# A change to a kernel

A Trainium2 kernel in raw Bass. Each change is traced through the code before it is run; then its result is given, and at the end why.

## The inputs

From the reference program:

~~~python
kernel_name = 'mk_recurrent_d2_jaxref_r8_1ca995'
~~~

The reference program's inputs, by name, type and shape:

~~~text
L0_attn_x: float32 [16, 256, 128]
L0_attn_W: float32 [128, 128]
L0_attn_b: float32 [128]
L0_ffn_shared_gate: float32 [256, 128]
L0_ffn_shared_up: float32 [256, 128]
L0_ffn_shared_down: float32 [128, 256]
L0_ffn_gate_w: float32 [8, 128, 256]
L0_ffn_up_w: float32 [8, 128, 256]
L0_ffn_down_w: float32 [8, 256, 128]
L0_ffn_router_w: float32 [8, 128]
L0_ffn_routing_bias: float32 [8]
L1_attn_Wqkv: float32 [128, 128]
L1_attn_temp: float32 [16, 1]
L1_attn_Wout: float32 [128, 128]
L1_attn_bout: float32 [128]
L1_ffn_Wp1: float32 [128, 128]
L1_ffn_bp1: float32 [128]
L1_ffn_Wp2: float32 [128, 8]
L1_ffn_bp2: float32 [8]
L1_ffn_W1: float32 [8, 128, 256]
L1_ffn_b1: float32 [8, 256]
L1_ffn_W2: float32 [8, 256, 128]
L1_ffn_b2: float32 [8, 128]
L1_ffn_Wo: float32 [128, 128]
L1_ffn_bo: float32 [128]
~~~

## The kernel

This version passes the check below. Parts that the changes do not touch are left out, as marked.

~~~python
from contextlib import ExitStack
import numpy as np
import concourse.bass as bass
from concourse import mybir
F32 = mybir.dt.float32
BF16 = mybir.dt.bfloat16
I32 = mybir.dt.int32
U32 = mybir.dt.uint32
ALU = mybir.AluOpType
ACT = mybir.ActivationFunctionType
AX = mybir.AxisListType.X
NB = 16
NT = 32
NC = 8
NE = 8
NU = 71
NG = 18
ROW = 130
NOWHERE = 1 << 20
EPS = 1e-5
CA = 3
NTS = (4 * CA, NT - 4 * CA)
SETS = (0, 3, 6, 8)
FULL = 8 * SETS[1] - 7
DONES = (8 * SETS[1] + 7, 8 * SETS[2] + 7, NU)
STRIDE = NT * 128 + 128
SPARE = NU - NT * 2
ROWS = NE * STRIDE + SPARE * 128
WARM = 18
# ... lines 30 to 33 left out
CK = _c
# ... lines 35 to 38 left out
AK = _c
# ... lines 40 to 44 left out
DK = _c
class Tally:
    def __init__(self):
        self.n = 0
    def up(self):
        self.n += 1
        return 1
def bc(ap, shape):
    return ap.unsqueeze(len(shape) - 1).broadcast_to(shape)
def program(nc, D, out):
    with ExitStack() as ctx:
        def sb(name, shape, dt=F32):
            return ctx.enter_context(nc.sbuf_tensor(name, shape, dt))
        def sem(name):
            return ctx.enter_context(nc.semaphore(name))
        X = sb("X", [128, NT, 128])
        XA = sb("XA", [128, NT, ROW])
        XB = sb("XB", [128, NT, ROW])
        XT = sb("XT", [128, NT * 128])
        FT = sb("FT", [128, NT * 128])
        F = sb("F", [128, NT, 137])
        S = sb("S", [128, NT, 128])
        SH = sb("SH", [128, NT, 128])
        C = sb("C", [128, CK])
        WA = sb("WA", [128, AK])
        WB = sb("WB", [128, 768])
        WE = sb("WE", [128, NE * 768])
        WD = sb("WD", [128, DK])
        DI = sb("DI", [128, 64], I32)
        EP = sb("EP", [128, 3, 1024])
        ST = sb("ST", [128, NT, 6])
        MV = sb("MV", [128, NT, 2])
        RS = sb("RS", [128, NT])
        NM = sb("NM", [128, 1])
        SU = sb("SU", [128, NT])
        EPSB = sb("EPSB", [128, 1])
        BFC = sb("BFC", [128, 3, 256], BF16)
        RW = sb("RW", [128, 8, 32])
        RB = sb("RB", [128, 512])
        HT = sb("HT", [128, 2, 128])
        POS = sb("POS", [128, 2, NT], I32)
        NI = sb("NI", [128, 2, 24], I32)
        EU = sb("EU", [128, 2])
        EI = sb("EI", [2, 128], I32)
        CI = sb("CI", [128, 8], I32)
        ONE = sb("ONE", [128, 160])
        XS = sb("XS", [128, 4, 4, ROW])
        XG = sb("XG", [128, 2, 512])
        SPT = sb("SPT", [128, 2, 32])
        YS = sb("YS", [128, 8, 128])
        SM = sb("SM", [128, 6, 16])
        A1 = sb("A1", [128, 3, 8])
        SEL = sb("SEL", [8, 3, 6, 8])
        SELI = sb("SELI", [8, 3, 8], U32)
        HHE = sb("HHE", [128, 3, 256])
        ROWS3 = sb("ROWS3", [128, 128], BF16)
        BR = sb("BR", [128, 128], BF16)
        BF = sb("BF", [8, 128])
        PS = [ctx.enter_context(nc.psum_tensor(f"PS{i}", [128, 512], F32)) for i in range(8)]
        ep_flat = EP[:, :, :].rearrange("p a b -> p (a b)")
        xb_flat = XB[:, :, :].rearrange("p t r -> p (t r)")
        xs_flat = XS[:, :, :, :].rearrange("p a b c -> p (a b c)")
        xg_flat = XG[:, :, :].rearrange("p a b -> p (a b)")
        R8 = xs_flat[:, 0:2048].rearrange("p (a b) -> p a b", a=8)
        ZB = YS[:, :, :].rearrange("p a b -> p (a b)")[:, 0:ROW]
        SGS, HHS = (ep_flat[:, 1536 * i:1536 * i + 1536].rearrange("p (a b) -> p a b", a=3) for i in range(2))
        E, PT = (EP[:, i, :].rearrange("p (k i j) -> p k i j", k=2, i=2) for i in (0, 2))
        WC = XT[:, 2048:4096].rearrange("p (a b) -> p a b", a=4)
        SGE = EP[:, 0, 0:768].rearrange("p (a b) -> p a b", a=3)
        s_flat, sh_flat = (T[:, :, :].rearrange("p t d -> p (t d)") for T in (S, SH))
        YC = xb_flat[:, 0:3072].rearrange("p (t s d) -> p t s d", s=2, d=128)
        WT = FT
        X1T = sh_flat
        WS = [s_flat[:, 0:514], s_flat[:, 514:1028], WB[:, 0:514], xb_flat[:, 3072:3586], xb_flat[:, 3586:4100]]
        W2 = XA[:, 16:32, :].rearrange("p t r -> p (t r)")[:, 0:2048]
        H1 = [T.rearrange("p (f n) -> p f n", f=2) for T in (XT[:, 0:512], XT[:, 512:1024], EP[:, 2, 0:512])]
        PXP = [XT[:, 1024 + 512 * i:1536 + 512 * i].rearrange("p (a b) -> p a b", a=2) for i in range(2)]
        BB = EP[:, 2, 512:1024].rearrange("p (c b i d) -> p c b i d", c=2, b=2, i=1)
        HB = RB[:, :].rearrange("p (b h) -> p b h", h=32)
        LG = C[:, CW["dist"][0]:CW["dist"][1]].rearrange("p (c i h) -> p c i h", c=8, i=4)
        MX = WA[:, 0:64].rearrange("p (c m) -> p c m", c=8)
        N2, RN, DOT, SPI, HM, ATT = (SM[:, i, :] for i in range(6))
        xs = nc.dram_tensor("xs_scratch", [ROWS, ROW], F32, kind="Internal").ap()
        wf = nc.dram_tensor("wf_scratch", [NE, 128, 514], F32, kind="Internal").ap()
        bf = nc.dram_tensor("bf_scratch", [NE, 128], F32, kind="Internal").ap()
        yc = nc.dram_tensor("yc_scratch", [NB * 128 * 4, 128], F32, kind="Internal").ap()
        d_x = [sem(f"d_x{c}") for c in range(8)]
        d_xh = sem("d_x_half")
        d_id, d_wa, d_c, d_di, d_fill, d_dist = (sem("d_" + n) for n in ("id", "wa", "c", "di", "fill", "dist"))
        d_wb, d_we, d_wd, d_out = sem("d_wb"), sem("d_we"), sem("d_wd"), sem("d_out")
        d_disp = [sem(f"d_disp{g}") for g in range(2)]
        d_xs = [sem(f"d_xs{i}") for i in range(4)]
        d_y = [sem(f"d_y{i}") for i in range(8)]
        d_yt = [sem(f"d_yt{c}") for c in range(8)]
        d_ws = [sem(f"d_ws{i}") for i in range(5)]
        d_bb = [sem(f"d_bb{i}") for i in range(2)]
        d_w1, d_w2, d_fz, d_fb = (sem("d_" + n) for n in ("w1", "w2", "fused", "fused_bias"))
        s_zero, s_const, s_xb = sem("empty_row"), sem("constants"), sem("xb_copied")
        s_rows3 = sem("rows3")
        s_vec = sem("vector_steps")
        s_mv, s_xba, s_xa, s_upper, s_cols, s_mask = (sem(n) for n in (
            "moments", "xb_copied_vector", "xa", "upper", "columns", "mask"))
        s_pos, s_places, s_ends, s_experts, s_emax, s_shift, s_su = (sem(n) for n in (
            "positions", "places", "ends", "experts", "scores_max", "shifted", "rowsum_inverse"))
        s_hh, s_wc, s_hhe, s_hm, s_mv1, s_xn, s_attn = (sem(n) for n in (
            "h_shared", "w_chosen", "h_expert", "head_mask", "moments1", "xn", "attention"))
        s_hb, s_ctr, s_pi, s_ot, s_lt, s_neg, s_chosen = (sem(n) for n in (
            "head_weights", "centered", "pi", "attn_out", "sel_logits", "sel_negmax", "chosen"))
        s_t, s_br, s_end, s_xnb = sem("ffn_out"), sem("bias_rows"), sem("end"), sem("xn_biased")
        s_fb, s_fz, p_fz, p_fb = sem("fused_bias"), sem("fused"), sem("pe_fused"), sem("pe_fused_bias")
        s_ya, s_acc, s_gs = sem("results_added"), sem("shared_added"), sem("end_gated")
        s_eu, p_eu = sem("unit_table"), sem("pe_unit_table")
        s_sd, s_xt, s_ft, s_f, s_prob, s_ex, s_s, s_sg, s_sh = (sem(n) for n in (
            "deviation", "xt", "ft", "f", "prob", "exp_scores", "s0", "silu_gate", "shared_out"))
        s_xg, s_sge, s_ys, s_gated, s_sd1, s_xt1, s_n2, s_w, s_a1 = (sem(n) for n in (
            "xg", "silu_expert", "ys", "gated", "deviation1", "xt1", "norm2", "w_kept", "a1"))
        s_selx, s_soft, s_px, s_h1, s_g1 = (sem(n) for n in (
            "sel_exp", "soft", "pi_spread", "h1", "end_silu"))
        p_xt, p_fl, p_f, p_rt, p_sc, p_mt, p_mix, p_g, p_u, p_dn = (sem("pe_" + n) for n in (
            "xt", "features", "f", "ranks", "scores", "max_turned", "mix", "gate", "up", "down"))
        p_xg, p_ge, p_ye, p_x1, p_qkv, p_hd, p_ht, p_a1, p_a2 = (sem("pe_" + n) for n in (
            "xg", "gate_up", "y", "xt1", "qkv", "heads", "heads_turned", "a1", "a2"))
        s_ht, s_hz = sem("heads_copied"), sem("head_weights_zeroed")
        p_sp, p_o1, p_fu, p_fo = (sem("pe_" + n) for n in ("spread", "out1", "ff_up", "ff_out"))
        def c_(n):
            return C[:, CW[n][0]:CW[n][1]]
        def a_(n):
            return WA[:, AW[n][0]:AW[n][1]]
        def d_(n):
            return WD[:, DW[n][0]:DW[n][1]]
        def tile(T, t, n=1):
            return T[:, t * 128:(t + n) * 128]
        def four(T, c):
            return T[:, 4 * c:4 * c + 4, 0:128]
        def results(c, s):
            return YC[:, 4 * (c % 3):4 * (c % 3) + 4, s, :]
        def w2v(b):
            return F[:, 2 * b:2 * b + 2, 0:128]
        def quarters(k):
            return PS[k][:, :].rearrange("p (i d) -> p i d", d=128)
        nu = [min(4, NU - 4 * g) for g in range(NG)]
        def table(engine, row, u, top):
            return nc.values_load_multi_w_load_instructions(
                EI[row:row + 1, u:u + 8], engines=(engine,), min_val=0, max_val=top,
                skip_runtime_bounds_check_because="the unit table holds experts' offsets and rows of the scratch")[1]
        def set_of(c):
            return 0 if c < SETS[1] else 1 if c < SETS[2] else 2
        ident = c_("ident")
        block = ctx.enter_context(nc.Block())
        @block.sync
        def _(e):
            def load_x(c):
                e.dma_start(X[:, 4 * c:4 * c + 4, :].rearrange("p (b i) d -> p b (i d)", b=2),
                            D["x"].rearrange("(c b) (p i) d -> c p b (i d)", b=2, i=2)[c]).then_inc(d_x[c], 16)
            def load_half(b):
                e.dma_start(X[:, 2 * b:2 * b + 2, :].rearrange("p i d -> p (i d)"),
                            D["x"].rearrange("(c b) (p i) d -> c b p (i d)", b=2, i=2)[0, b]).then_inc(d_x[0] if b else d_xh, 16)
            load_half(0)
            e.dma_start(C[:, 0:129], D["consts"][:, 0:129]).then_inc(d_id, 16)
            load_half(1)
            e.dma_start(WB[:, :], D["wb"]).then_inc(d_wb, 16)
            load_x(1)
            e.dma_start(WA[:, :], D["wa"]).then_inc(d_wa, 16)
            load_x(2)
            for c in range(3, 5):
                load_x(c)
            lo = CW["dist"][0]
            e.dma_start(C[:, 129:lo], D["consts"][:, 129:lo]).then_inc(d_c, 16)
            e.dma_start(DI[:, :], D["dest"]).then_inc(d_di, 16)
            for c in range(5, 8):
                load_x(c)
            e.wait_ge(s_zero, 2)
            e.dma_start(xs[NE * STRIDE:ROWS, :].rearrange("(u p) r -> p u r", p=128),
                        ZB[:, :].unsqueeze(1).broadcast_to([128, SPARE, ROW])).then_inc(d_fill, 16)
            e.dma_start(C[:, lo:CK], D["consts"][:, lo:CK]).then_inc(d_dist, 16)
            e.dma_start(WE[:, :], D["we"]).then_inc(d_we, 16)
            e.dma_start(WD[:, :], D["wd"]).then_inc(d_wd, 16)
            row = {}
            def fetch(u):
                g, j = divmod(u, 4)
                if u == 0:
                    e.wait_ge(s_experts, 1)
                    e.wait_ge(d_disp[0], 16 * 2 * NTS[0])
                if u == FULL:
                    e.wait_ge(d_fill, 16 * (NE + 1))
                    e.wait_ge(d_disp[1], 16 * 2 * NTS[1])
                if u >= 16:
                    e.wait_ge(p_xg, g - 3)
                    e.wait_ge(d_y[u % 8], 16 * ((u - 16) // 8 + 1))
                if u % 8 == 0:
                    row[u // 8] = table(mybir.EngineType.SP, 1, u, ROWS - 128)
                e.dma_start(XS[:, g % 4, j, :], xs[bass.ds(row[u // 8][u % 8], 128), :]).then_inc(d_xs[g % 4], 16)
            def collect(c):
                if c in SETS:
                    last = DONES[set_of(c)]
                    for u in range(last - 8, last):
                        e.wait_ge(d_y[u % 8], 16 * (u // 8 + 1))
                if c >= 3:
                    e.wait_ge(s_ya, c - 2)
                e.dma_start(YC[:, 4 * (c % 3):4 * (c % 3) + 4, :, :].rearrange("p (b t) s d -> p b (t s d)", b=2),
                            yc.rearrange("(c b p q) d -> c p b (q d)", c=NC, b=2, q=4)[c]).then_inc(d_yt[c], 16)
            def expert1(b):
                s, g = b % 5, set_of(b // 2)
                i = b - 2 * SETS[g]
                if i == 0:
                    e.wait_ge(s_chosen, g + 1)
                if b == 0:
                    e.wait_ge(d_w1, 16)
                    e.wait_ge(d_fz, 64)
                    e.wait_ge(d_fb, 16)
                    e.wait_ge(p_mix, NB)
                if b >= 5:
                    e.wait_ge(p_fo, b - 4)
                if b >= 4:
                    e.wait_ge(s_xnb, b // 2 - 1)
                v = nc.values_load(SELI[i:i + 1, g, 0:1], engines=(mybir.EngineType.SP,), min_val=0, max_val=7,
                                   skip_runtime_bounds_check_because="the index of the largest of eight")
                e.dma_start(WS[s], wf[bass.ds(v, 1)].rearrange("o p k -> p (o k)")).then_inc(d_ws[s], 16)
                e.dma_start(BB[:, b // 2 % 2, b % 2, 0, :], bf[bass.ds(v, 1), :].broadcast_to([128, 128])).then_inc(d_bb[b // 2 % 2], 16)
            def copy_w1():
                e.dma_start(wf[:, :, 0:258], D["w1"]).then_inc(d_w1, 16)
            def load_w2():
                e.wait_ge(d_disp[1], 16 * 2 * NTS[1])
                e.dma_start(W2, D["w2"]).then_inc(d_w2, 16)
            def store_w2(j):
                e.wait_ge(s_fz, j + 1)
                e.dma_start(wf[2 * j:2 * j + 2, :, 258:514].rearrange("o p k -> p o k"),
                            W2[:, 512 * j:512 * j + 512].rearrange("p (o k) -> p o k", o=2)).then_inc(d_fz, 16)
            def store_b():
                e.wait_ge(s_fb, 1)
                e.dma_start(bf, BF[:, :]).then_inc(d_fb, 16)
            def store(c):
                e.wait_ge(s_end, c + 1)
                e.dma_start(out.rearrange("(c b) (p i) d -> c p b (i d)", b=2, i=2)[c],
                            X[:, 4 * c:4 * c + 4, :].rearrange("p (b i) d -> p b (i d)", b=2)).then_inc(d_out, 16)
            def ends():
                e.wait_ge(s_ends, 1)
                for i in range(NE):
                    end = nc.values_load(CI[0:1, i:i + 1], engines=(mybir.EngineType.SP,), min_val=0, max_val=ROWS - 128,
                                         skip_runtime_bounds_check_because="an expert's last row lies ahead of the next one's first")
                    e.dma_start(xs[bass.ds(end, 128), :], ZB[:, :]).then_inc(d_fill, 16)
            copy_w1()
            fetch(0)
            fetch(1)
            fetch(2)
            fetch(3)
            ends()
            fetch(4)
            fetch(5)
            fetch(6)
            fetch(7)
            fetch(8)
            fetch(9)
            fetch(10)
            fetch(11)
            fetch(12)
            fetch(13)
            fetch(14)
            fetch(15)
            load_w2()
            fetch(16)
            fetch(17)
            fetch(18)
            fetch(19)
            fetch(20)
            fetch(21)
            fetch(22)
            fetch(23)
            fetch(24)
            fetch(25)
            fetch(26)
            fetch(27)
            fetch(28)
            fetch(29)
            fetch(30)
            fetch(31)
            fetch(32)
            fetch(33)
            fetch(34)
            fetch(35)
            fetch(36)
            fetch(37)
            fetch(38)
            fetch(39)
            fetch(40)
            fetch(41)
            fetch(42)
            fetch(43)
            fetch(44)
            collect(0)
            fetch(45)
            fetch(46)
            fetch(47)
            collect(1)
            fetch(48)
            store_w2(0)
            store_b()
            collect(2)
            fetch(49)
            fetch(50)
            fetch(51)
            fetch(52)
            fetch(53)
            fetch(54)
            fetch(55)
            fetch(56)
            fetch(57)
            fetch(58)
            fetch(59)
            fetch(60)
            fetch(61)
            fetch(62)
            fetch(63)
            fetch(64)
            fetch(65)
            fetch(66)
            fetch(67)
            collect(3)
            fetch(68)
            collect(4)
            collect(5)
            fetch(69)
            fetch(70)
            store_w2(1)
            store_w2(2)
            store_w2(3)
            expert1(0)
            expert1(1)
            expert1(2)
            expert1(3)
            expert1(4)
            collect(6)
            collect(7)
            expert1(5)
            expert1(6)
            expert1(7)
            expert1(8)
            expert1(9)
            expert1(10)
            expert1(11)
            expert1(12)
            store(0)
            expert1(13)
            expert1(14)
            expert1(15)
            store(1)
            store(2)
            store(3)
            store(4)
            store(5)
            store(6)
            store(7)
            e.wait_ge(d_out, 16 * NC)
        @block.tensor
        def _(e):
            def warm(n):
                for _ in range(n):
                    e.matmul(PS[6][:, 0:256], BFC[:, 1, 0:128], BFC[:, 1, :], start=True, stop=True)
            def when(free, n):
                if free is not None:
                    e.wait_ge(free, n)
            def turn_first(k, free=None, n=0):
                e.wait_ge(d_id, 16)
                e.wait_ge(s_xa, 1)
                when(free, n)
                for j in range(2):
                    m = e.transpose(PS[k][:, j * 128:(j + 1) * 128], XA[:, j, 0:128], ident)
                m.then_inc(p_xt, 1)
            def turn_in(c, k, free=None, n=0):
                e.wait_ge(s_xa, c + 2)
                when(free, n)
                for j in range(0 if c else 2, 4):
                    m = e.transpose(PS[k][:, j * 128:(j + 1) * 128], XA[:, 4 * c + j, 0:128], ident)
                m.then_inc(p_xt, 1)
            def features(b, k, free=None, n=0):
                e.wait_ge(s_xt, b // 2 + 2 if b else 1)
                if b == 0:
                    e.wait_ge(d_wa, 16)
                when(free, n)
                for i in range(2):
                    m = e.matmul(PS[k][:, i * 137:(i + 1) * 137], tile(XT, 2 * b + i), WA[:, 0:137], start=True, stop=True)
                m.then_inc(p_fl, 1)
            def ranks(g, k, free=None, n=0):
                w = 8 * NTS[g]
                e.wait_ge(s_mask, g + 1)
                if g == 0:
                    e.wait_ge(s_upper, 1)
                when(free, n)
                e.matmul(PS[k][:, 0:w], BFC[:, 0, 0:128], BFC[:, 2, 0:w], start=True, stop=True)
                e.matmul(PS[k][:, 256:256 + w], BFC[:, 1, 0:128], BFC[:, 2, 0:w], start=True, stop=True).then_inc(p_rt, 1)
            def turn_f(c, k, free=None, n=0):
                e.wait_ge(s_f, 2 * c + 2)
                when(free, n)
                for j in range(4):
                    m = e.transpose(PS[k][:, j * 128:(j + 1) * 128], F[:, 4 * c + j, 0:128], ident)
                m.then_inc(p_f, 1)
            def gate(j, k, free=None, n=0):
                c, f = divmod(j, 2)
                if j == 0:
                    e.wait_ge(s_xt, 1)
                    e.wait_ge(d_wb, 16)
                    when(free, n)
                    e.matmul(PS[k][:, 0:256], WB[:, 0:128], tile(XT, 0, 2), start=True, stop=True)
                    e.wait_ge(s_xt, 2)
                    e.matmul(PS[k][:, 256:512], WB[:, 0:128], tile(XT, 2, 2), start=True, stop=True).then_inc(p_g, 1)
                    return
                e.wait_ge(s_xt, c + 2)
                when(free, n)
                e.matmul(PS[k][:, :], WB[:, f * 128:(f + 1) * 128], tile(XT, 4 * c, 4),
                         start=True, stop=True).then_inc(p_g, 1)
            def up(j, k, free=None, n=0):
                c, f = divmod(j, 2)
                when(free, n)
                e.matmul(PS[k][:, :], WB[:, 256 + f * 128:256 + (f + 1) * 128], tile(XT, 4 * c, 4),
                         start=True, stop=True).then_inc(p_u, 1)
            def down(c, k, free=None, n=0):
                e.wait_ge(s_hh, 2 * c + 2)
                when(free, n)
                for t in range(4):
                    for f in range(2):
                        m = e.matmul(PS[k][:, t * 128:(t + 1) * 128], HHS[:, (2 * c + f) % 3, t * 128:(t + 1) * 128],
                                     WB[:, 512 + f * 128:512 + (f + 1) * 128], start=f == 0, stop=f == 1)
                m.then_inc(p_dn, 1)
# ... lines 468 to 491 left out
            def unit_rows(k, free=None, n=0):
                e.wait_ge(s_eu, 1)
                when(free, n)
                e.transpose(PS[k][0:2, 0:128], EU[:, :], ident).then_inc(p_eu, 1)
            def turn_x(g, k, free=None, n=0):
                e.wait_ge(d_xs[g % 4], 64 * (g // 4) + 16 * nu[g])
                when(free, n)
                for j in range(nu[g]):
                    m = e.transpose(PS[k][:, j * 128:(j + 1) * 128], XS[:, g % 4, j, 0:128], ident)
                m.then_inc(p_xg, 1)
# ... lines 502 to 523 left out
            def bias_row(k):
                e.matmul(quarters(k), ROWS3[:, :], BR[:, :].unsqueeze(1).broadcast_to([128, 4, 128]),
                         start=True, stop=False)
            def turn1(c, k, free=None, n=0):
                e.wait_ge(s_xn, c + 1)
                when(free, n)
                for i in range(4):
                    m = e.transpose(PS[k][:, i * 128:(i + 1) * 128], XA[:, 4 * c + i, 0:128], ident)
                m.then_inc(p_x1, 1)
# ... lines 533 to 545 left out
            def turn_h(c, k, free=None, n=0):
                e.wait_ge(s_ht, c + 1)
                when(free, n)
                e.transpose(PS[k][:, 0:128], HT[:, c % 2, :], ident).then_inc(p_ht, 1)
# ... lines 550 to 555 left out
            def choose2(g, k, free=None, n=0):
                nb = 2 * (SETS[g + 1] - SETS[g])
                e.wait_ge(s_a1, g + 1)
                when(free, n)
                e.matmul(PS[k][0:nb, 0:8], A1[:, g, 0:nb], d_("wp2"), start=True, stop=True).then_inc(p_a2, 1)
# ... lines 561 to 588 left out
            def ff_out(b, k, free=None, n=0):
                s, h = b % 5, b % 2
                e.wait_ge(s_h1, b + 1)
                when(free, n)
                for i in range(2):
                    for f in range(2):
                        m = e.matmul(PS[k][:, (2 * h + i) * 128:(2 * h + i + 1) * 128], H1[b % 3][:, f, i * 128:(i + 1) * 128],
                                     WS[s][:, 258 + f * 128:258 + (f + 1) * 128], start=f == 0, stop=f == 1)
                m.then_inc(p_fo, 1)
# ... lines 598 to 606 left out
            def fuse_b(k, free=None, n=0):
                e.wait_ge(d_wd, 16)
                when(free, n)
                e.matmul(PS[k][0:8, 0:128], d_("b2"), d_("wo"), start=True, stop=True).then_inc(p_fb, 1)
# ... lines 611 to 971 left out
            out1(1, 2)
            ff_up(11, 1, s_gs, 1)
            spread(10, 7)
            spread(11, 3, s_w, 7)
# ... lines 976 to 979 left out
            ff_up(12, 5, s_t, 6)
            out1(4, 2, s_gs, 2)
            out1(5, 4)
            spread(12, 1)
            ff_up(13, 0, s_gs, 3)
            spread(13, 3)
            ff_up(14, 6, s_gs, 4)
            spread(14, 5, s_h1, 13)
            ff_out(12, 7)
            spread(15, 2, s_gs, 5)
            ff_up(15, 0, s_h1, 14)
            ff_out(13, 7)
# ... lines 992 to 996 left out
        def _(e):
# ... lines 998 to 1013 left out
            def stats_first():
                e.wait_ge(d_xh, 16)
                moments(0, 2, s_mv)
            def norm_first():
                e.wait_ge(s_sd, 1)
                normalize(0, 2, s_xa)
            def stats0(c):
                e.wait_ge(d_x[c], 16)
                moments(4 * c if c else 2, 4 if c else 2, s_mv)
            def norm0(c):
                e.wait_ge(s_sd, c + 2)
                normalize(4 * c if c else 2, 4 if c else 2, s_xa)
            def copy_b(c):
                e.wait_ge(s_xa, c + 2)
                e.tensor_copy(four(XB, c), four(XA, c)).then_inc(s_xba, 1)
# ... lines 1029 to 1034 left out
            def upper():
                e.wait_ge(d_c, 16)
                e.tensor_copy(BFC[:, 0, 0:128], c_("upper")).then_inc(s_upper, 1)
            def slots():
                e.wait_ge(d_di, 16)
                e.tensor_copy(XA[:, :, 128].bitcast(I32), DI[:, 0:32])
                e.tensor_copy(XB[:, :, 128].bitcast(I32), DI[:, 32:64])
# ... lines 1042 to 1054 left out
            def routing(g):
                n = NTS[g]
                return n, slice(4 * CA * g, 4 * CA * g + n), [R8[:, i, 0:8 * n].rearrange("p (e t) -> p e t", e=NE)
                                                              for i in range(8)]
            def te(ap):
                return ap.rearrange("p e t -> p t e")
# ... lines 1061 to 1063 left out
                def over_e(ap):
                    return ap[:, ts].unsqueeze(1).broadcast_to([128, NE, n])
# ... lines 1066 to 1075 left out
            def best(g):
                e.wait_ge(s_prob, g + 1)
                top(g, 1, m1, i1, 4)
# ... lines 1079 to 1176 left out
            def unit_rows(k):
                e.wait_ge(p_eu, 1)
                e.tensor_copy(EI[:, :], PS[k][0:2, 0:128]).then_inc(s_experts, 1)
            def scores(b, kp):
                k = b % 2
                e.wait_ge(p_sc, b + 1)
                if b == 0:
                    e.wait_ge(d_dist, 16)
                    e.wait_ge(s_hh, 2 * NC)
                elif b >= 2:
                    e.wait_ge(s_ex, b - 1)
# ... lines 1188 to 1193 left out
            def shift(b, k):
                e.wait_ge(p_mt, b + 1)
                e.tensor_tensor(E[:, b % 2, :, :], E[:, b % 2, :, :],
                                PS[k][:, 0:256].unsqueeze(1).broadcast_to([128, 2, 256]), ALU.subtract).then_inc(s_shift, 1)
            def inverse(b, k):
                e.wait_ge(p_mix, b + 1)
                e.reciprocal(SU[:, 2 * b:2 * b + 2], PS[k][:, 128:258:129]).then_inc(s_su, 1)
            def hidden(u, k):
                e.wait_ge(s_sge, u + 1)
                if u >= 3:
                    e.wait_ge(p_ye, u - 2)
                e.tensor_tensor(HHE[:, u % 3, :], SGE[:, u % 3, :], PS[k][:, 256:512], ALU.mult).then_inc(s_hhe, 1)
# ... lines 1206 to 1233 left out
            def fuse_b(k):
                e.wait_ge(p_fb, 1)
                e.tensor_tensor(BF[:, :], PS[k][0:8, 0:128], d_("bo")[0:8, :], ALU.add).then_inc(s_vec, v.up())
                e.wait_ge(s_vec, v.n)
                e.tensor_scalar(BF[:, :], BF[:, :], 0.3, None, ALU.mult).then_inc(s_fb, 1)
            x1, dotted = {}, {}
            def add_results(c):
                e.wait_ge(d_yt[c], 16)
                e.wait_ge(p_mix, 2 * c + 2)
                e.tensor_tensor(four(F, c), results(c, 0), results(c, 1), ALU.add).then_inc(s_ya, 1)
            def add_shared(c):
                e.wait_ge(s_sh, c + 1)
                e.wait_ge(s_ya, c + 1)
                e.tensor_tensor(four(F, c), four(F, c), four(SH, c), ALU.add).then_inc(s_acc, 1)
            def gate_s(c):
                e.wait_ge(s_gated, c + 1)
                e.wait_ge(s_s, 2 * c + 2)
                e.tensor_tensor(four(F, c), four(F, c), four(S, c), ALU.mult).then_inc(s_vec, v.up())
                x1[c] = v.n
            def gate_x(c):
                e.wait_ge(s_vec, x1[c])
                e.tensor_tensor(four(X, c), four(X, c), four(F, c), ALU.add).then_inc(s_vec, v.up())
                x1[c] = v.n
            def stats1(c):
                e.wait_ge(s_vec, x1[c])
                moments(4 * c, 4, s_mv1)
            def norm1(c):
                e.wait_ge(s_sd1, c + 1)
                if c >= 4:
                    e.wait_ge(d_fz, 64)
                normalize(4 * c, 4, s_xn)
# ... lines 1265 to 1301 left out
            def share(c):
                e.wait_ge(s_soft, c + 1)
                e.tensor_reduce(MX[:, c, 4:8], LG[:, c, :, :], AX, ALU.add).then_inc(s_vec, v.up())
                e.wait_ge(s_vec, v.n)
                e.reciprocal(MX[:, c, 4:8], MX[:, c, 4:8]).then_inc(s_vec, v.up())
                e.wait_ge(s_vec, v.n)
                e.tensor_tensor(LG[:, c, :, :], LG[:, c, :, :], bc(MX[:, c, 4:8], [128, 4, 16]), ALU.mult).then_inc(s_pi, 1)
            def pi(k):
                return PS[k][:, 0:256].rearrange("p (i n) -> p i n", i=2)
            def dots(b, k):
                e.wait_ge(p_sp, b + 1)
                e.tensor_tensor_reduce(w2v(b), pi(k), w2v(b), 1.0, 0.0, ALU.mult, ALU.add,
                                       DOT[:, b:b + 1]).then_inc(s_vec, v.up())
                if b % 2 == 0:
                    if b:
                        e.wait_ge(s_vec, dotted[b - 2])
                    for h in range(2):
                        e.tensor_tensor_reduce(SPT[:, h, :].rearrange("p (i n) -> p i n", i=2),
                                               PS[k][:, 256 + 32 * h:288 + 32 * h].rearrange("p (i n) -> p i n", i=2),
                                               c_("head").unsqueeze(1).broadcast_to([128, 2, 16]), 1.0, 0.0, ALU.mult, ALU.add,
                                               SPI[:, b + h:b + h + 1]).then_inc(s_vec, v.up())
                dotted[b] = v.n
            def attn_out(b, k):
                w = tile(WT, 2 * b, 2).rearrange("p (i n) -> p i n", i=2)
                e.wait_ge(s_w, b // 2 + 1)
                e.wait_ge(s_attn, b // 2 + 1)
                e.scalar_tensor_tensor(out=w, in0=pi(k), scalar=ATT[:, b:b + 1], in1=w, op0=ALU.mult, op1=ALU.mult).then_inc(s_ot, 1)
            def attention(c):
                bb = slice(2 * c, 2 * c + 2)
                e.wait_ge(s_vec, max(dotted[2 * c], dotted[2 * c + 1]))
                e.scalar_tensor_tensor(out=DOT[:, bb], in0=SPI[:, bb], scalar=1e-8, in1=DOT[:, bb], op0=ALU.add,
                                       op1=ALU.add).then_inc(s_vec, v.up())
                e.wait_ge(s_vec, v.n)
                e.reciprocal(DOT[:, bb], DOT[:, bb]).then_inc(s_vec, v.up())
                e.wait_ge(s_vec, v.n)
                e.scalar_tensor_tensor(out=ATT[:, bb], in0=SPI[:, bb], scalar=1e-8, in1=DOT[:, bb], op0=ALU.add,
                                       op1=ALU.mult).then_inc(s_attn, 1)
            def add_bias(c):
                e.wait_ge(p_x1, c + 1)
                e.wait_ge(d_bb[c % 2], 32 * (c // 2 + 1))
                xn = four(XA, c).rearrange("p (b i) d -> p b i d", b=2)
                e.tensor_tensor(xn, xn, BB[:, c % 2, :, :, :].broadcast_to([128, 2, 2, 128]), ALU.add).then_inc(s_xnb, 1)
            def ff_out(c, k):
                e.wait_ge(p_fo, 2 * c + 2)
                e.wait_ge(p_hd, c + 1)
                e.wait_ge(s_xnb, c + 1)
                e.wait_ge(s_vec, max(dotted[2 * c], dotted[2 * c + 1]))
                e.scalar_tensor_tensor(out=four(F, c), in0=PS[k][:, :].rearrange("p (i d) -> p i d", i=4), scalar=0.3,
                                       in1=four(XA, c), op0=ALU.mult, op1=ALU.add).then_inc(s_t, 1)
            def end_s(c, k):
                e.wait_ge(s_g1, c + 1)
                e.wait_ge(p_o1, c + 1)
                e.scalar_tensor_tensor(out=four(F, c), in0=PS[k][:, :].rearrange("p (i d) -> p i d", i=4), scalar=-1.0,
                                       in1=four(F, c), op0=ALU.mult, op1=ALU.mult).then_inc(s_gs, 1)
            def end_x(c):
                e.wait_ge(s_gs, c + 1)
                e.tensor_tensor(four(X, c), four(X, c), four(F, c), ALU.add).then_inc(s_end, 1)
            stats_first()
            stats0(0)
# ... lines 1361 to 1661 left out
            center(2, 5)
            attn_out(0, 7)
            add_bias(0)
            norm1(4)
            norm1(5)
            share(2)
            dots(2, 3)
            dots(3, 7)
            attn_out(1, 2)
            attention(1)
            weigh(3)
            add_bias(1)
            attn_out(2, 3)
            attn_out(3, 7)
            weigh(4)
            dots(4, 6)
            center(3, 0)
            dots(5, 4)
            sel_logits(1, 5)
            ff_out(0, 2)
            select(1)
            attention(2)
            add_results(6)
            attn_out(4, 6)
            add_shared(6)
            add_results(7)
            share(3)
            attn_out(5, 4)
            add_shared(7)
            add_bias(2)
            gate_s(6)
            gate_s(7)
            center(4, 7)
            gate_x(6)
            gate_x(7)
            stats1(6)
            stats1(7)
            dots(6, 2)
            add_bias(3)
            ff_out(1, 5)
            norm1(6)
            norm1(7)
            ff_out(2, 3)
            dots(7, 0)
            share(4)
            attention(3)
            add_bias(4)
            attn_out(6, 2)
            weigh(5)
            attn_out(7, 0)
            ff_out(3, 6)
            dots(8, 2)
            dots(9, 1)
            weigh(6)
            attention(4)
            add_bias(5)
            sel_logits(2, 7)
            center(5, 5)
            weigh(7)
            attn_out(8, 2)
            attn_out(9, 1)
            center(6, 0)
            share(5)
            share(6)
            end_s(0, 1)
            center(7, 0)
            select(2)
            share(7)
            dots(10, 7)
            dots(11, 3)
            end_x(0)
            attention(5)
            ff_out(4, 4)
            attn_out(10, 7)
            attn_out(11, 3)
            ff_out(5, 5)
            end_s(1, 2)
            end_s(2, 0)
            end_s(3, 6)
            end_x(1)
            end_x(2)
            end_x(3)
            end_s(4, 2)
            dots(12, 1)
            end_s(5, 4)
            dots(13, 3)
            end_x(4)
            attention(6)
            add_bias(6)
            attn_out(12, 1)
            dots(14, 5)
            dots(15, 2)
            attn_out(13, 3)
            add_bias(7)
            attention(7)
            ff_out(6, 7)
            attn_out(14, 5)
            attn_out(15, 2)
            ff_out(7, 1)
            end_x(5)
            end_s(6, 3)
            end_s(7, 7)
            end_x(6)
            end_x(7)
        @block.scalar
        def _(e):
            def deviation(t, done):
                e.activation(RS[:, t], MV[:, t, 1], ACT.Sqrt, bias=EPSB[:, :], scale=1.0).then_inc(done, 1)
            def root_first():
                e.wait_ge(s_mv, 1)
                deviation(slice(0, 2), s_sd)
            def root0(c):
                e.wait_ge(s_mv, c + 2)
                deviation(slice(4 * c if c else 2, 4 * c + 4), s_sd)
            def first_root():
                e.wait_ge(s_const, 1)
                e.activation(NM[:, :], EPSB[:, :], ACT.Sqrt, bias=0.0, scale=1.0)
            def turn_first(k):
                e.wait_ge(p_xt, 1)
                e.activation(tile(XT, 0, 2), PS[k][:, 0:256], ACT.Copy, bias=0.0, scale=1.0).then_inc(s_xt, 1)
            def turn_in(c, k):
                e.wait_ge(p_xt, c + 2)
                lo = 0 if c else 2
                e.activation(tile(XT, 4 * c + lo, 4 - lo), PS[k][:, lo * 128:512], ACT.Copy, bias=0.0, scale=1.0).then_inc(s_xt, 1)
            def turn_f(c, k):
                e.wait_ge(p_f, c + 1)
                e.activation(tile(FT, 4 * c, 4), PS[k][:, :], ACT.Copy, bias=0.0, scale=1.0).then_inc(s_ft, 1)
            def prob(g):
                lo = 4 * CA * g
                e.wait_ge(s_f, (lo + NTS[g]) // 2)
                e.activation(R8[:, 1, 0:8 * NTS[g]].rearrange("p (e t) -> p e t", e=NE),
                             F[:, lo:lo + NTS[g], 129:137].rearrange("p t e -> p e t"), ACT.Sigmoid, bias=0.0,
                             scale=1.0).then_inc(s_prob, 1)
            def up(j, k):
                e.wait_ge(p_g, j + 1)
                if j >= 3:
                    e.wait_ge(s_hh, j - 2)
                e.activation(SGS[:, j % 3, :], PS[k][:, :], ACT.Silu, bias=0.0, scale=1.0).then_inc(s_sg, 1)
            def down(c, k):
                e.wait_ge(p_dn, c + 1)
                e.activation(SH[:, 4 * c:4 * c + 4, :], quarters(k), ACT.Copy, bias=0.0, scale=1.0).then_inc(s_sh, 1)
            def scores(b):
                k = b % 2
                e.wait_ge(s_shift, b + 1)
                if b == 0:
                    e.wait_ge(p_dn, NC)
                elif b >= 2:
                    e.wait_ge(p_mix, b - 1)
                e.activation(PT[:, k, :, :], E[:, k, :, :], ACT.Exp, bias=0.0, scale=1.0).then_inc(s_ex, 1)
            def mix(b, k):
                e.wait_ge(p_mix, b + 1)
                e.wait_ge(s_su, b + 1)
                for i in range(2):
                    t = 2 * b + i
                    m = e.activation(S[:, t, :], PS[k][:, i * 129:i * 129 + 128], ACT.Copy, bias=0.0,
                                     scale=SU[:, t:t + 1])
                m.then_inc(s_s, 1)
            def turn_x(g, k):
                e.wait_ge(p_xg, g + 1)
                if g >= 2:
                    e.wait_ge(p_ge, 4 * (g - 1))
                e.activation(XG[:, g % 2, 0:nu[g] * 128], PS[k][:, 0:nu[g] * 128], ACT.Copy, bias=0.0,
                             scale=1.0).then_inc(s_xg, 1)
            def gate(u, k):
                e.wait_ge(p_ge, u + 1)
                if u == 0:
                    e.wait_ge(s_ex, NB)
                if u >= 3:
                    e.wait_ge(s_hhe, u - 2)
                e.activation(SGE[:, u % 3, :], PS[k][:, 0:256], ACT.Silu, bias=0.0, scale=1.0).then_inc(s_sge, 1)
# ... lines 1832 to 1840 left out
            def gated(c):
                e.wait_ge(s_acc, c + 1)
                e.activation(four(F, c), four(F, c), ACT.Silu, bias=0.0, scale=1.0).then_inc(s_gated, 1)
            def root1(c):
                e.wait_ge(s_mv1, c + 1)
                deviation(slice(4 * c, 4 * c + 4), s_sd1)
            def turn1(c, k):
                e.wait_ge(p_x1, c + 1)
                e.activation(tile(X1T, 4 * c, 4), PS[k][:, :], ACT.Copy, bias=0.0, scale=1.0).then_inc(s_xt1, 1)
# ... lines 1850 to 1856 left out
            def keep(c, k):
                e.activation(tile(WT, 4 * c, 4), PS[k][:, :], ACT.Copy, bias=0.0, scale=1.0).then_inc(s_w, 1)
            def choose1(g, k):
                nb = 2 * (SETS[g + 1] - SETS[g])
                e.wait_ge(p_a1, g + 1)
                e.activation(A1[:, g, 0:nb], PS[k][:, 0:nb], ACT.Gelu, bias=d_("bp1"), scale=1.0).then_inc(s_a1, 1)
            def sel_exp(g):
                nb = 2 * (SETS[g + 1] - SETS[g])
                e.wait_ge(s_neg, g + 1)
                e.activation(SEL[0:nb, g, 2, :], SEL[0:nb, g, 0, :], ACT.Exp, bias=SEL[0:nb, g, 1, 0:1], scale=1.0,
                             accum_out=SEL[0:nb, g, 3, 0:1]).then_inc(s_selx, 1)
            def heads(c, k):
                e.wait_ge(p_hd, c + 1)
                e.activation(HT[:, c % 2, :], PS[k][:, 0:128], ACT.Copy, bias=0.0, scale=1.0).then_inc(s_ht, 1)
            def soft(c):
                e.wait_ge(s_ctr, c + 1)
                e.activation(LG[:, c, :, :], LG[:, c, :, :], ACT.Exp, bias=0.0, scale=1.0).then_inc(s_soft, 1)
# ... lines 1874 to 1891 left out
            def fuse(j, k):
                e.wait_ge(p_fz, j + 1)
                e.activation(W2[:, 512 * j:512 * j + 512], PS[k][:, :], ACT.Copy, bias=0.0, scale=1.0).then_inc(s_fz, 1)
            def gate1(c):
                e.wait_ge(s_t, c + 1)
                e.activation(four(F, c), four(F, c), ACT.Silu, bias=0.0, scale=1.0).then_inc(s_g1, 1)
# ... lines 1898 to 2207 left out
            ff_up(7, 7)
            expand(4)
            turn1(7, 1)
            ff_up(8, 4)
            squares(6, 3)
            choose1(2, 4)
            heads(5, 7)
            ff_up(9, 5)
            squares(7, 6)
            heads(6, 0)
            soft(5)
            sel_exp(2)
            soft(6)
            heads(7, 7)
            expand(5)
            keep(6, 3)
            keep(7, 6)
            soft(7)
            ff_up(10, 5)
            ff_up(11, 1)
            gate1(1)
            gate1(2)
            gate1(3)
            gate1(4)
            gate1(5)
            expand(6)
            expand(7)
            ff_up(12, 5)
            ff_up(13, 0)
            ff_up(14, 6)
            ff_up(15, 0)
            gate1(6)
            gate1(7)
        @block.gpsimd
        def _(e):
            e.memset(EPSB[:, :], EPS).then_inc(s_const, 1)
            e.memset(BFC[:, 1, :], 1.0).then_inc(s_const, 1)
            e.memset(ONE[:, :], 1.0).then_inc(s_const, 1)
            e.memset(ZB[:, :], 0.0).then_inc(s_zero, 1)
            e.wait_ge(s_zero, 1)
            e.memset(ZB[:, 128:129].bitcast(I32), NOWHERE).then_inc(s_zero, 1)
            e.memset(ROWS3[:, :], 0.0).then_inc(s_rows3, 1)
            e.wait_ge(s_rows3, 1)
            for r in (0, 64, 96):
                e.memset(ROWS3[r:r + 1, :], 1.0).then_inc(s_rows3, 1)
            e.wait_ge(s_rows3, 4)
            for c in range(CA):
                e.wait_ge(s_xa, c + 2)
                e.tensor_copy(four(XB, c), four(XA, c)).then_inc(s_xb, 1)
            def disp(t):
                g = 0 if t < 4 * CA else 1
                if t == 0:
                    e.wait_ge(s_cols, 1)
                    e.wait_ge(s_places, 1)
                    e.wait_ge(s_xb, CA)
                elif t == 4 * CA:
                    e.wait_ge(s_cols, 2)
                    e.wait_ge(s_places, 2)
                    e.wait_ge(s_xba, NC - CA)
                for s, T in ((0, XA), (1, XB)):
                    e.indirect_dma_start(out=xs, out_offset=bass.IndirectOffsetOnAxis(ap=POS[:, s, t:t + 1], axis=0),
                                         in_=T[:, t, :], in_offset=None, bounds_check=NE * STRIDE - 1,
                                         oob_is_err=False).then_inc(d_disp[g], 16)
            def scat(u):
                g, j = divmod(u, 4)
                e.wait_ge(s_ys, u + 1)
                e.indirect_dma_start(out=yc,
                                     out_offset=bass.IndirectOffsetOnAxis(ap=XS[:, g % 4, j, 128:129].bitcast(U32), axis=0),
                                     in_=YS[:, u % 8, :], in_offset=None, bounds_check=NB * 128 * 4 - 1,
                                     oob_is_err=False).then_inc(d_y[u % 8], 16)
            disp(0)
            disp(1)
            disp(2)
            disp(3)
            disp(4)
            disp(5)
            disp(6)
            disp(7)
            disp(8)
            disp(9)
            disp(10)
            disp(11)
            disp(12)
            disp(13)
            disp(14)
            disp(15)
            disp(16)
            disp(17)
            disp(18)
            disp(19)
            disp(20)
            disp(21)
            disp(22)
            disp(23)
            disp(24)
            disp(25)
            disp(26)
            disp(27)
            disp(28)
            disp(29)
            disp(30)
            disp(31)
            scat(0)
            scat(1)
            scat(2)
            scat(3)
            scat(4)
            scat(5)
            scat(6)
            scat(7)
            scat(8)
            scat(9)
            scat(10)
            scat(11)
            scat(12)
            scat(13)
            scat(14)
            scat(15)
            scat(16)
            scat(17)
            scat(18)
            scat(19)
            scat(20)
            scat(21)
            scat(22)
            scat(23)
            scat(24)
            scat(25)
            scat(26)
            scat(27)
            scat(28)
            scat(29)
            scat(30)
            scat(31)
            scat(32)
            scat(33)
            scat(34)
            scat(35)
            scat(36)
            scat(37)
            scat(38)
            scat(39)
            scat(40)
            scat(41)
            scat(42)
            scat(43)
            scat(44)
            scat(45)
            scat(46)
            scat(47)
            scat(48)
            scat(49)
            scat(50)
            scat(51)
            scat(52)
            scat(53)
            scat(54)
            scat(55)
            scat(56)
            scat(57)
            scat(58)
            scat(59)
            scat(60)
            scat(61)
            scat(62)
            scat(63)
            scat(64)
            scat(65)
            scat(66)
            scat(67)
            scat(68)
            scat(69)
            scat(70)
def constants():
    p = np.arange(128)
    c = np.zeros((128, CK), np.float32)
    def put(name, a):
        c[:, CW[name][0]:CW[name][1]] = a
    put("ident", np.eye(128, dtype=np.float32))
    i = 2 * p[:, None, None, None] + np.arange(2)[None, :, None, None]
    j = 2 * p[None, None, None, :] + np.arange(2)[None, None, :, None]
    put("dist", (np.clip(np.abs(i - j), 0, 10).astype(np.float32) * np.float32(0.01)).reshape(128, 512))
    put("one", np.ones((128, 1), np.float32))
    put("upper", (p[:, None] < p[None, :]).astype(np.float32))
    put("e8", (np.arange(8) - 8).astype(np.float32)[None, :])
    put("unit", (128 * p).astype(np.float32)[:, None])
    put("head", (p[:, None] // 8 == np.arange(16)[None, :]).astype(np.float32))
    put("lb", (STRIDE * np.concatenate([np.arange(NE)] * 5 + [[NE]])).astype(np.float32)[None, :])
    put("next", 768 * np.array(([1] * 7 + [-7]) * 4 + [1] * 7 + [0]).astype(np.float32)[None, :])
    put("whole", (np.repeat([0, 0, 127], NE) - STRIDE * np.tile(np.arange(NE), 3)).astype(np.float32)[None, :])
    t = np.arange(NT)
    slot0 = ((t[None, :] // 2 * 128 + p[:, None]) * 4 + 2 * (t[None, :] % 2)).astype(np.int32)
    return c, np.concatenate([slot0, slot0 + 1], axis=1).astype(np.int32)
def layout(a):
    def rep(v):
        return np.broadcast_to(v.reshape(1, -1), (128, v.size))
    def halves(m):
        return np.concatenate([m[0:128], m[128:256]], axis=1)
    consts, dest = constants()
    one = np.ones(1, np.float32)
    wa = np.concatenate([a["L0_attn_W"].T, rep(0 * one), a["L0_ffn_router_w"].T, rep(a["L0_attn_b"]), rep(one),
                         rep(a["L0_ffn_routing_bias"])], axis=1)
    wb = np.concatenate([a["L0_ffn_shared_gate"].T, a["L0_ffn_shared_up"].T, halves(a["L0_ffn_shared_down"].T)], axis=1)
    we = np.concatenate([np.concatenate([a["L0_ffn_gate_w"][e], a["L0_ffn_up_w"][e], halves(a["L0_ffn_down_w"][e])], axis=1)
                         for e in range(NE)], axis=1)
    temp = a["L1_attn_temp"].reshape(16)
    wd = np.concatenate([a["L1_attn_Wqkv"].T, a["L1_attn_Wout"].T, a["L1_ffn_Wp1"], a["L1_ffn_Wp2"],
                         a["L1_ffn_bp1"].reshape(128, 1), rep(a["L1_ffn_bp2"]), rep(temp), rep(a["L1_attn_bout"]),
                         rep(a["L1_ffn_bo"]), a["L1_ffn_Wo"], a["L1_ffn_b2"].T], axis=1)
    w1 = np.stack([np.concatenate([a["L1_ffn_b1"][e].reshape(2, 128).T, a["L1_ffn_W1"][e]], axis=1) for e in range(NE)])
    w2 = np.concatenate([a["L1_ffn_W2"][e].T for e in range(NE)], axis=1)
    return {"x": a["L0_attn_x"], "consts": consts, "dest": dest, "wa": wa, "wb": wb, "we": we, "wd": wd, "w1": w1, "w2": w2}
def kernel(**inputs):
    import concourse.bacc as bacc
    from concourse.bass_utils import run_bass_kernel_spmd as run
    nc = bacc.Bacc("TRN2", target_bir_lowering=False, num_devices=1)
    arrays = {n: np.ascontiguousarray(v) for n, v in layout({k: np.asarray(v) for k, v in inputs.items()}).items()}
    aps = {n: nc.dram_tensor(f"in_{n}", v.shape, mybir.dt.from_np(v.dtype), kind="ExternalInput").ap()
           for n, v in arrays.items()}
    out = nc.dram_tensor("out_0", (16, 256, 128), F32, kind="ExternalOutput").ap()
    program(nc, aps, out)
    r = run(nc, [{f"in_{n}": v for n, v in arrays.items()}], core_ids=[0])
    return r.results[0]["out_0"]
~~~

## The check

Each version is built for the chip and then run in the instruction-level simulator with its race detector on. The run must end, and the outputs must be finite and agree with the reference within bounds. A version can fail by a data race, a semaphore race, a deadlock, NaN or inf, wrong values, a read of memory that it has not written, or a refusal by the build. The simulator fills memory that was never written with NaN and refuses most reads of bytes that still belong to an earlier tile. The race detector takes semaphore waits and drains, with what follows from them, as order. Queue order serves between TensorE's matmuls and transposes, except in the row-tile case below; on another engine it does not order a compute instruction's write after an earlier compute instruction's read, whatever the distance. It also counts as data races, when nothing orders them, two engines on one PSUM bank and 32-partition quadrant, reads included; two matmuls from different row tiles of one tiling mode into one bank and quadrant; and two Pool instructions in which different Q7 cores both read or both write the same 16 partitions, the cores being counted from each operand's start partition. A wait on an engine's compute instruction covers its earlier compute instructions. Most reads of SBUF or PSUM bytes last written under another tensor's name are refused, padding included.

## Change 1, to the kernel above

~~~diff
--- before.py
+++ after.py
@@ -131,6 +131,7 @@
         d_x = [sem(f"d_x{c}") for c in range(8)]
         d_xh = sem("d_x_half")
         d_id, d_wa, d_c, d_di, d_fill, d_dist = (sem("d_" + n) for n in ("id", "wa", "c", "di", "fill", "dist"))
+        d_keep = [sem(f"d_keep{c}") for c in range(6)]
         d_wb, d_we, d_wd, d_out = sem("d_wb"), sem("d_we"), sem("d_wd"), sem("d_out")
         d_disp = [sem(f"d_disp{g}") for g in range(2)]
         d_xs = [sem(f"d_xs{i}") for i in range(4)]
@@ -273,8 +274,12 @@
             def store_b():
                 e.wait_ge(s_fb, 1)
                 e.dma_start(bf, BF[:, :]).then_inc(d_fb, 16)
+            def keep_x(c):
+                e.wait_ge(s_mv1, c + 1)
+                e.dma_start(out.rearrange("(c b) (p i) d -> c p b (i d)", b=2, i=2)[c],
+                            X[:, 4 * c:4 * c + 4, :].rearrange("p (b i) d -> p b (i d)", b=2)).then_inc(d_keep[c], 16)
             def store(c):
-                e.wait_ge(s_end, c + 1)
+                e.wait_ge(s_end, c - 5)
                 e.dma_start(out.rearrange("(c b) (p i) d -> c p b (i d)", b=2, i=2)[c],
                             X[:, 4 * c:4 * c + 4, :].rearrange("p (b i) d -> p b (i d)", b=2)).then_inc(d_out, 16)
             def ends():
@@ -383,18 +388,18 @@
             expert1(10)
             expert1(11)
             expert1(12)
-            store(0)
+            keep_x(0)
             expert1(13)
             expert1(14)
             expert1(15)
-            store(1)
-            store(2)
-            store(3)
-            store(4)
-            store(5)
+            keep_x(1)
+            keep_x(2)
+            keep_x(3)
+            keep_x(4)
+            keep_x(5)
             store(6)
             store(7)
-            e.wait_ge(d_out, 16 * NC)
+            e.wait_ge(d_out, 16 * 14)
         @block.tensor
         def _(e):
             def warm(n):
@@ -1729,7 +1734,6 @@
             share(7)
             dots(10, 7)
             dots(11, 3)
-            end_x(0)
             attention(5)
             ff_out(4, 4)
             attn_out(10, 7)
@@ -1738,14 +1742,10 @@
             end_s(1, 2)
             end_s(2, 0)
             end_s(3, 6)
-            end_x(1)
-            end_x(2)
-            end_x(3)
             end_s(4, 2)
             dots(12, 1)
             end_s(5, 4)
             dots(13, 3)
-            end_x(4)
             attention(6)
             add_bias(6)
             attn_out(12, 1)
@@ -1758,7 +1758,6 @@
             attn_out(14, 5)
             attn_out(15, 2)
             ff_out(7, 1)
-            end_x(5)
             end_s(6, 3)
             end_s(7, 7)
             end_x(6)
@@ -2275,6 +2274,12 @@
                                      out_offset=bass.IndirectOffsetOnAxis(ap=XS[:, g % 4, j, 128:129].bitcast(U32), axis=0),
                                      in_=YS[:, u % 8, :], in_offset=None, bounds_check=NB * 128 * 4 - 1,
                                      oob_is_err=False).then_inc(d_y[u % 8], 16)
+            def finish(c):
+                e.wait_ge(s_gs, c + 1)
+                e.wait_ge(d_keep[c], 16)
+                for b in range(2):
+                    e.dma_start(out.rearrange("(c b) (p i) d -> c b p i d", b=2, i=2)[c, b],
+                                F[:, 4 * c + 2 * b:4 * c + 2 * b + 2, 0:128], accum_op=ALU.add).then_inc(d_out, 16)
             disp(0)
             disp(1)
             disp(2)
@@ -2378,6 +2383,12 @@
             scat(68)
             scat(69)
             scat(70)
+            finish(0)
+            finish(1)
+            finish(2)
+            finish(3)
+            finish(4)
+            finish(5)
 def constants():
     p = np.arange(128)
     c = np.zeros((128, CK), np.float32)
~~~

### Trace

1. The diff, hunk by hunk.
   - New semaphores `d_keep[0..5]`.
   - New SP helper `keep_x(c)`: waits `s_mv1`, copies X chunk c to `out`, increments `d_keep[c]`. `store(c)` now waits `s_end >= c - 5`.
   - SP tail: `store(0..5)` become `keep_x(0..5)`, and the final wait becomes `16 * 14`.
   - Vector: `end_x(0..5)` removed in three hunks. They wrote X, read F and incremented `s_end`.
   - Pool: new helper `finish(c)`: waits `s_gs` and `d_keep[c]`, then issues two accumulating DMAs from F into `out` that increment `d_out`.
   - Pool tail: `finish(0..5)` after `scat(70)`.

2. Semaphore supply. The listed declarations come to about 145, and six more give about 151. The Trainium skill's overview gives 256 on the core, of which some are reserved, so space likely remains. No SBUF or PSUM is added.

3. `keep_x`: does X chunk c hold its middle value when read? `gate_x(c)` writes `four(X, c)` and increments `s_vec`. `stats1(c)` waits `s_vec, x1[c]` and then calls `moments(4 * c, 4, s_mv1)`. The body of `moments` is left out, but `root1(c)` waits `s_mv1, c + 1`, which fits one increment per chunk in order. For c=0, `s_mv1 >= 1` can only follow the vector's wait on gate_x(0). For c=5 the value 6 follows gate_x(5) in the same way. So the write of X is ordered before the DMA read.

4. Does anything write X chunk c after that? The printed writers of X are the input loads, `gate_x` and `end_x`. The loads precede the moments of layer 0. `end_x(0..5)` are gone, and `end_x(6)` and `end_x(7)` touch tiles 24..31, while keep_x(5) ends at tile 23. None of the aliases (`WC`, `WT`, `X1T`, `W2`, `H1` and the rest) lies over X. `normalize(4 * c, 4, s_xn)` has its body left out; its consumer `turn1` reads XA, so its result goes there. No overlapping write is found.

5. `store` thresholds. `s_end` is now incremented only by end_x(6) and end_x(7), so it reaches 1 and then 2. store(6) waits 6-5=1 and store(7) waits 7-5=2. The first increment is end_x(6)'s and the second is end_x(7)'s, on one in-order queue, so each store sees its own chunk. Both values are reachable.

6. Waits that relied on the removed `end_x`. `s_end` has one printed waiter, `store`. The printed TensorE waits near the end use `s_gs`, `s_t`, `s_h1` and `s_w`, none of them incremented by end_x. `end_x` incremented no `s_vec` and called no `v.up()`, so the tally counts do not shift. A wait on `s_end` in left-out lines cannot be checked.

7. `finish`: is F final? `end_s(c, k)` writes `four(F, c)` with `then_inc(s_gs, 1)`. The printed calls run 0, then 1, 2, 3, then 4, 5, then 6, 7, so `s_gs >= c + 1` means end_s(c) is complete. For c=0 the value is 1; for c=3 it is 4; for c=5 it is 6. Later vector writers of F are `dots(12..15)` through `w2v(b)` on tiles 2b, 24..31, and ff_out, gate1 and end_s for chunks 6 and 7, also tiles 24..31. finish(5) reads tiles 20..23. There is no overlap in either direction.

8. Sign and value. end_s forms F = (PSUM * -1) * F, and the old end_x added it to X. Now `out` receives X from keep_x and F is added. It is the same float32 sum, up to operand order. The X used is the one after gate_x, exactly what end_x would have read.

9. Shapes and rows. keep_x uses `"(c b) (p i) d -> c p b (i d)"`, so X tile 4c+2b+i on partition p goes to batch 2c+b, row 2p+i. finish uses `"(c b) (p i) d -> c b p i d"[c, b]`, shape [128, 2, 128], from `F[:, 4 * c + 2 * b:4 * c + 2 * b + 2, 0:128]`, also [128, 2, 128]. With c=0, b=1 the F tiles are 2..3 and the batch is 1. With c=5, b=1 they are tiles 22..23 and batch 11. Columns 128..136 of F are excluded. The SBUF side steps partitions in dim 0 only, and the last dim is contiguous on both sides.

10. Is the accumulate legal? The Trainium skill's DMA page restricts per-element accumulate to DMAs issued from GpSimd, and these are. Both dtypes are float32, so no cast arises. The page also warns that an accumulate reads its destination and writes it later, with nothing holding the bytes. Can another access of those bytes be in flight? keep_x(c) is waited for at its full 16 on its own `d_keep[c]`. The two b halves write different batches, and different c write different batches. store(6) and store(7) write batches 12..15, while finish reaches 11 at most. Each destination element is named once per DMA. The warning is met.

11. `d_out` total. Six finishes of two DMAs give 12, plus two stores gives 14; 14*16 = 224, the constant waited for. Can other increments meet that wait early? 224 is the sum of all increments, so it needs every one, and there is no intermediate wait. SP and Pool both increment this semaphore, which was SP-only before. The Trainium skill has both DMA forms deliver a total of 16 per transfer and advises a dedicated semaphore per use; a full-total wait stays unambiguous. Whether the build objects to mixed issuers is not shown.

12. Deadlock. Pool reaches finish after scat(70), which needs only `s_ys`. finish(c) then needs `d_keep[c]` from SP. SP reaches keep_x(0) after expert1(12), as store(0) did, with a wait on stats1(0) that was met earlier. expert1(13..15) wait on `p_fo` up to 11 and `s_xnb` up to 6, from TensorE and Vector, which never wait on Pool's finish or on `d_keep` in printed lines. keep_x(1..5) follow freely. SP's last wait needs finish, which needs only `s_gs` up to 6 and `d_keep`. There is no cycle.

13. Completeness at the end. Each `d_keep` is waited for by Pool before its accumulate, and every accumulate is counted in `d_out`, so `out` is fully landed when SP finishes. Neighbouring Pool work, the scatters, writes `yc` and reads YS and XS, disjoint from F and `out`.

14. Weighing. No fault follows from the printed lines. The riskiest new access is the read-modify-write of `out` after the copy of X; `e.wait_ge(d_keep[c], 16)` closes it, with `e.wait_ge(s_gs, c + 1)` for F. The leftover risks are `d_out` incremented from two kinds of issuing queue and an unseen use of `s_end`. The forecast is a pass.

Verdict before the run: it passes the check (chance of passing: 86 in 100).

### Result

The version failed with a semaphore race.

~~~text
SemaphoreRace: SP (I-1059) increments semaphore 124:d_out from 192 to 208 and is not ordered after Pool (I-7242)'s wait for it >= 192, which can be met by Pool (I-7207) (incremented it to 16), Pool (I-7208) (incremented it to 32), Pool (I-7211) (incremented it to 48), Pool (I-7212) (incremented it to 64), Pool (I-7215) (incremented it to 80), Pool (I-7216) (incremented it to 96), Pool (I-7219) (incremented it to 112), Pool (I-7220) (incremented it to 128), Pool (I-7223) (incremented it to 144), Pool (I-7224) (incremented it to 160), Pool (I-7227) (incremented it to 176), Pool (I-7228) (incremented it to 192) and also by Pool (I-7208) (incremented it to 32), Pool (I-7211) (incremented it to 48), Pool (I-7212) (incremented it to 64), Pool (I-7215) (incremented it to 80), Pool (I-7216) (incremented it to 96), Pool (I-7219) (incremented it to 112), Pool (I-7220) (incremented it to 128), Pool
~~~

## Trying a fix

The message sets an SP increment of `d_out` from 192 to 208 against a Pool wait for at least 192. Pool's own share is 192: six calls of `finish`, two DMAs each, 16 per DMA. SP adds 32 through `store(6)` and `store(7)`. No printed Pool line waits on `d_out`, so the wait is likely added behind Pool's last DMA. The visible list, which is cut, first meets it with Pool's twelve increments; SP's could stand in for some of them. SP's increment is ordered neither after that wait nor after the increments counted. The line that set this off is `finish`'s `then_inc(d_out, 16)`. A repair can give Pool's accumulates a semaphore of their own, with SP waiting for both totals. Ordering the stores behind `finish` would add a needless dependency. No other printed semaphore is incremented by DMAs of both queues.

~~~diff
--- before.py
+++ after.py
@@ -133,4 +133,5 @@
         d_id, d_wa, d_c, d_di, d_fill, d_dist = (sem("d_" + n) for n in ("id", "wa", "c", "di", "fill", "dist"))
         d_keep = [sem(f"d_keep{c}") for c in range(6)]
+        d_add = sem("d_add")
         d_wb, d_we, d_wd, d_out = sem("d_wb"), sem("d_we"), sem("d_wd"), sem("d_out")
         d_disp = [sem(f"d_disp{g}") for g in range(2)]
@@ -400,5 +401,6 @@
             store(6)
             store(7)
-            e.wait_ge(d_out, 16 * 14)
+            e.wait_ge(d_out, 16 * 2)
+            e.wait_ge(d_add, 16 * 12)
         @block.tensor
         def _(e):
@@ -2280,5 +2282,5 @@
                 for b in range(2):
                     e.dma_start(out.rearrange("(c b) (p i) d -> c b p i d", b=2, i=2)[c, b],
-                                F[:, 4 * c + 2 * b:4 * c + 2 * b + 2, 0:128], accum_op=ALU.add).then_inc(d_out, 16)
+                                F[:, 4 * c + 2 * b:4 * c + 2 * b + 2, 0:128], accum_op=ALU.add).then_inc(d_add, 16)
             disp(0)
             disp(1)
~~~

`d_add` receives exactly 192, all from Pool, so a wait for 192 needs every accumulate and has no increment left to race. `d_out` receives exactly 32 from SP's two stores. SP waits for both totals before it ends, so all of `out` has landed. The new risk is one more semaphore, about 152 by the trace's count. A fault hidden behind the first, in the accumulates or in left-out lines, remains possible but unlikely. Chance of passing: 91 in 100.

The patched version passed the check.

The pass confirms that Pool's and SP's completions can be counted apart; the patched version was not run on a chip. The patch cures the reported race: the count of 192 on `d_add` now needs all of Pool's accumulates. No part of the change and no overlap is given up, only one more semaphore is used, and no other printed place needs mending. The try's wait at Pool's end, marked likely, stays a guess at code not printed.

## Why change 1 failed

The deciding rule is that of a wait for at least a count: an increment left out of the count is safe if it is ordered after the wait, or after the increments that were counted. SP's stores wait on `s_end` alone and meet neither condition. The Trainium skill's DMA page gives the matching hazard, DMAs in flight that share one semaphore. In the starting kernel every printed `d_out` increment was SP's.

On a chip (not run), SP's `e.wait_ge(d_out, 16 * 14)` needs all 224, so every DMA has landed before SP ends. No printed Pool work follows the ambiguous wait. Likely only the checker objects.

The trace in hindsight. Step 11 went wrong. It noticed that "SP and Pool both increment this semaphore, which was SP-only before" and cited the advice to dedicate a semaphore. It then closed with "there is no intermediate wait" and "a full-total wait stays unambiguous".

That assumed the printed SP wait was the only one; the message shows a second, on Pool. The Pool wait itself is not printed, but the printed code showed the change of pattern. Every other printed DMA semaphore, such as `d_y`, `d_disp`, `d_fill` and `d_fz`, is incremented from one issuing engine. `finish` and `store` share `d_out` with no order between them, since one waits on `s_gs` and `d_keep` and the other on `s_end`.

Step 14 listed the mixed issuers as a leftover risk and still forecast a pass. The counts 12 + 2 = 14 and 224 are right. Step 7 lists `gate1` among the vector writers of F, but `gate1` is in the scalar block; its chunks 6 and 7 are still tiles 24..31, so the conclusion stands. The data orders in steps 3 to 10 are not contradicted, and the patched version, which keeps those lines, passed.

To carry over. When a change makes a second engine's DMAs increment an existing completion semaphore with no order between the two, suspect a semaphore race even if the one printed wait asks for the full total. A wait for one engine's share, printed or not, can be met by the other's increments, and it races with an increment that is ordered neither after it nor after the increments it counted.
